# A change to a kernel

A Trainium2 kernel in raw Bass. Each change is traced through the code before it is run; then its result is given, and at the end why.

## The inputs

From the reference program:

~~~python
kernel_name = 'mk_gnn_preln_d2_gnn_r8_1206c7'
~~~

The reference program's inputs, by name, type and shape:

~~~text
x: float32 [12500, 256]
src: int32 [200000]
dst: int32 [200000]
edge_attr_16: float32 [200000, 16]
edge_attr_4: float32 [200000, 4]
L0_gnn_W_up0: float32 [64, 64]
L0_gnn_W_up1: float32 [64, 64]
L0_gnn_M1: float32 [16, 64]
L0_gnn_M2: float32 [64, 64]
L0_gnn_M3: float32 [64, 64]
L0_gnn_M4: float32 [64, 256]
L0_gnn_W_lin0: float32 [64, 64]
L0_gnn_W_lin1: float32 [64, 64]
L0_gnn_Wsc0: float32 [64, 64]
L0_gnn_Wsc1: float32 [64, 64]
L0_gnn_Wc0: float32 [64, 5]
L0_gnn_Wc1: float32 [64, 4]
L0_gnn_WB0: float32 [64, 64]
L0_gnn_WB1: float32 [64, 64]
L0_gnn_gamma0: float32 [64]
L0_gnn_beta0: float32 [64]
L0_gnn_gamma1: float32 [64]
L1_gnn_W1: float32 [256, 256]
L1_gnn_al1: float32 [4, 64]
L1_gnn_ar1: float32 [4, 64]
L1_gnn_b1: float32 [256]
L1_gnn_W2: float32 [256, 256]
L1_gnn_al2: float32 [4, 64]
L1_gnn_ar2: float32 [4, 64]
L1_gnn_b2: float32 [256]
~~~

## The kernel

This version passes the check below. Parts that the changes do not touch are left out, as marked.

~~~python
from contextlib import ExitStack
import numpy as np
import concourse.bass as bass
from concourse import mybir
F32, I32, BF16 = mybir.dt.float32, mybir.dt.int32, mybir.dt.bfloat16
ALU, ACT = mybir.AluOpType, mybir.ActivationFunctionType
X = mybir.AxisListType.X
P = 128
N, E, C, H, HID, R = 12500, 200000, 64, 4, 64, 16
D = 4 * C
NT = -(-N // P)
NP_ = NT * P
NPAIR = NT // 2
NQUAD = -(-NT // 4)
VALID = N - (NT - 1) * P
HALF = 4 * P
SBT = 32
SB = -(-E // (SBT * P))
T = SB * SBT
EP = T * P
TG = 14
TP = T // TG
CH = EP // P
# ... lines 24 to 30 stand in the diff
SPARE = 4
BIG = 1.0e30
SKIP = float(1 << 22)
EPS = 1e-5
assert FILLED > 0 and 0 < LAST <= SBT and EC <= EP and NT % 2 == 0 and T == TG * TP and EP == P * CH and T % 8 == 0 and SB % 2 == 1
class Signal:
    def __init__(self, sem, per=1, inc=1, ahead=0):
        self.sem, self.per, self.inc, self.base = sem, per, inc, ahead * per * inc
    def at(self, i, k=None, back=0):
        k = (self.per if k is None else k) - back * self.per
        return i * (self.per * self.inc) + (self.base + k * self.inc)
class Count:
    def __init__(self, sem):
        self.sem, self.n = sem, 0
# ... lines 45 to 48 left out
def bc(ap, dim, shape):
    return ap.unsqueeze(dim).to_broadcast(shape)
def col(ap, n):
    return bass.IndirectOffsetOnAxis(ap=ap[:, n:n + 1], axis=0)
# ... lines 53 to 58 left out
def program(nc, a, out):
    q = Shared()
    q.a, q.out, q.sems = a, out, []
    top = ExitStack()
    with top:
# ... lines 64 to 67 left out
        def sb(ctx, name, shape, dt=F32):
            return ctx.enter_context(nc.sbuf_tensor(unique(name), shape, dt))
        def pb(ctx, name, shape, dt=F32):
            return ctx.enter_context(nc.psum_tensor(unique(name), shape, dt))
        def sem(name):
            q.sems.append(nc.alloc_semaphore(name=unique(name)))
            return q.sems[-1]
        def dram(name, shape, dt=F32):
            return nc.dram_tensor(name, shape, dt, kind="Internal").ap()
        q.sb, q.pb, q.sem = sb, pb, sem
# ... lines 78 to 88 left out
        q.behind_d = dram("behind", (1 + P * P,))
        q.iota_f = sb(top, "iota_f", [P, P])
        q.ident = sb(top, "ident", [P, P])
        q.seg_add, q.seg_back, q.seg_mul = (sb(top, "seg_" + n, [P, SB * H * (SBT + 1)], BF16) for n in ("add", "back", "mul"))
        q.samep = sb(top, "samep", [P, CH])
        q.chunk_node, q.chunk_at, q.chunk_head, q.chunk_fix = (sb(top, "chunk_" + n, [P, 1], I32) for n in ("node", "at", "head", "fix"))
        q.chunk_link = sb(top, "chunk_link", [P, H])
        q.chunk_whole = sb(top, "chunk_whole", [H, P])
        q.head_idx = sb(top, "head_idx", [TP, TG], I32)
        q.fix_idx = sb(top, "fix_idx", [TP, TG], I32)
        q.row_idx = sb(top, "row_idx", [P, P], I32)
        q.first_idx = sb(top, "first_idx", [P, P], I32)
        q.unit = sb(top, "unit", [P, 2 * H])
        q.eps_c = sb(top, "eps_c", [P, 1])
        q.stat = sb(top, "stat", [P, 4])
        q.wl = sb(top, "wl", [P, 2, C])
        q.wbd, q.wsd = (sb(top, n, [P, 2, P]) for n in ("wbd", "wsd"))
        q.wc, q.gmm = sb(top, "wc", [P, 9]), sb(top, "gmm", [P, 3])
# ... lines 107 to 130 left out
def head(nc, q):
    a, sb, pb = q.a, q.sb, q.pb
    line = a["dst_line"]
    B, XB, EB = 3, 5, 4
    LAG = 6
    with ExitStack() as c:
        ii = sb(c, "ii", [P, P], I32)
        d, dp = sb(c, "d", [TP, TG, P], I32), sb(c, "dp", [TP, TG, 2], I32)
        same, pos, lp = (sb(c, n, [TP, TG, P]) for n in ("same", "pos", "lp"))
# ... lines 140 to 154 left out
        ps = [pb(c, f"ps_s{k}", [P, 4, P]) for k in range(2)]
        hist, pre = pb(c, "hist", [P, P]), pb(c, "pre", [P, 1])
        pT = [pb(c, f"pT{b}", [P, 2, 2 * P]) for b in range(2)]
        pU = [pb(c, f"pU{b}", [P, 2, D]) for b in range(2)]
# ... lines 159 to 168 left out
        own = Count(q.sem("hd_pool"))
        made = {"lay": []}
        lay = [(src, dst, g0) for src, dst in ((lp, q.lastpos), (same, q.whole)) for g0 in range(0, TG, 4)]
# ... lines 172 to 174 left out
        with nc.Block(no_gpsimd_drain=True) as block:
            @block.vector
            def _(eng):
                def flags():
                    n = dv.up(eng.memset(same[:, :, P - 1:P], 0.0))
                    eng.wait_ge(s_d, 32)
                    n = dv.up(eng.tensor_tensor(same[:, :, 0:P - 1], d[:, :, 0:P - 1], d[:, :, 1:P], ALU.is_equal))
# ... lines 182 to 190 left out
                    made["pos"] = dv.up(eng.tensor_scalar(pos[:, :, :], same[:, :, :], -1.0, 1.0, ALU.mult, ALU.add))
                    eng.wait_ge(dv.sem, k)
                    for j, v in enumerate((hi, lo)):
                        made["oh"] = dv.up(eng.tensor_tensor(oh[:, j, :, :], bc(v[:, :], 2, [TP, TG, P]),
                                                             bc(q.iota_f[:TP, :], 1, [TP, TG, P]), ALU.is_equal))
                    eng.wait_ge(dv.sem, made["pos"])
                    n = dv.up(eng.tensor_tensor(pos[:, :, :], pos[:, :, :], bc(q.iota_f[:TP, :], 1, [TP, TG, P]), ALU.mult))
                    eng.wait_ge(dv.sem, n)
                    made["lp"] = dv.up(eng.tensor_tensor_scan(flat(lp), flat(same), flat(pos), 0.0, ALU.mult, ALU.add))
                def counts():
# ... lines 201 to 210 left out
                    made["whole"] = dv.up(eng.tensor_copy(same[:, :, :], bc(wh[:, :], 2, [TP, TG, P])))
# ... lines 212 to 251 left out
                def before(i):
                    here = slice(2 * i, 2 * i + 2)
# ... lines 254 to 258 left out
                    n = dv.up(eng.tensor_tensor(le[:, i % 2, :, :], ends[i % EB][:, :, :], bc(q.node_id[:, here], 2, [P, 2, P]), ALU.is_le))
# ... lines 260 to 272 left out
                for i in range(NPAIR):
# ... lines 274 to 282 left out
                    for j in range(compared(i - 1), compared(i)):
                        before(j)
                eng.wait_ge(dv.sem, made["lay"][-1])
            @block.gpsimd
            def _(eng):
                eng.iota(ii[:, :], pattern=[[1, P]], base=0, channel_multiplier=0).then_inc(s_io, 1)
                n = own.up(eng.memset(q.ident[:, :], 0.0))
                eng.wait_ge(own.sem, n)
# ... lines 291 to 293 left out
                eng.wait_ge(own.sem, n)
                eng.affine_select(out=q.upper[:, :], in_=q.upper[:, :], compare_op=ALU.is_gt, fill=0.0, base=0,
                                  pattern=[[1, P]], channel_multiplier=-1).then_inc(s_up, 1)
                eng.iota(fi_i[:, :], pattern=[[TP * P, TG]], base=0, channel_multiplier=P).then_inc(s_fi, 1)
                eng.iota(q.chunk_at[:, :], pattern=[[1, 1]], base=-1, channel_multiplier=CE)
                eng.iota(q.node_id[:, :], pattern=[[P, P]], base=0, channel_multiplier=1).then_inc(s_nid, 1)
# ... lines 300 to 302 left out
                for i in range(NPAIR):
                    if i >= EB:
                        eng.wait_ge(s_le, i - EB + 1)
                    for k in range(2):
                        eng.indirect_dma_start(out=ends[i % EB][:, k, :], out_offset=None, in_=a["dst_rows"],
                                               in_offset=col(q.cut_idx, 2 * i + k)).then_inc(s_end[i % EB], 16)
# ... lines 309 to 346 left out
            def _(eng):
# ... lines 348 to 358 left out
                def laid(n):
                    src, dst, g0 = lay[n]
                    eng.wait_ge(dv.sem, max(made["lp"] if src is lp else made["whole"], made["lay"][n - 2] if n > 1 else 0))
# ... lines 362 to 391 left out
            def _(eng):
# ... lines 393 to 397 left out
                for i in range(NPAIR + 1):
# ... lines 399 to 408 left out
                    if i > 0:
# ... lines 410 to 413 left out
                        eng.activation(up[p % B][:, :, :], pU[p % 2][:, :, :], ACT.Copy).then_inc(s_row, 1)
def layer0_edges(nc, q):
    a, sb, pb = q.a, q.sb, q.pb
    B = 4
    K = 2 * B
    BOTH = 3
    with ExitStack() as c:
# ... lines 421 to 423 left out
        at = sb(c, "at", [4 * R, 2, HALF])
        sh = sb(c, "sh", [P, B, 8, 4])
        gb = sb(c, "gb", [P, B, 8, 5, C])
# ... lines 427 to 439 left out
        s_at = [Signal(q.sem(f"at{m}"), inc=16, ahead=1) for m in range(2)]
        s_sh = [Signal(q.sem(f"sh{g}"), inc=16) for g in range(B)]
        s_g = [Signal(q.sem(f"g{k}"), per=4, inc=16) for k in range(K)]
        s_mm = Signal(q.sem("mm"), per=6)
        s_si = Signal(q.sem("si"), per=6)
        s_mm.base = s_si.base = 4
        s_pt = Signal(q.sem("pt"), per=K)
        s_ts = Signal(q.sem("ts"), per=K)
        s_sq = Signal(q.sem("sq"), per=K)
        s_sel = Signal(q.sem("sel"), per=K, ahead=1)
        s_use = Signal(q.sem("use"), per=K, ahead=1)
        s_msg = Signal(q.sem("msg"), per=K, ahead=1)
        s_sum = Signal(q.sem("sum"), per=K, ahead=1)
        s_ev = Signal(q.sem("ev"), per=K, ahead=1)
        s_st = [Signal(q.sem(f"st{k}"), per=2, inc=16, ahead=1) for k in range(4)]
        dv = Signal(q.sem("dv"), per=4 * K, ahead=1)
# ... lines 456 to 466 left out
        with nc.Block() as block:
            @block.sync
            def _(eng):
                for s in s_st:
                    eng.sem_inc(s.sem, s.base)
# ... lines 472 to 475 left out
                def body(i, last):
                    for k in range(1, K + 1):
                        eng.wait_ge(s_ev.sem, s_ev.at(i, k - 1))
                        eng.nop(nofuse=True)
                        eng.dma_start(out_v[i * K + (k - 1), :, :, :], ost[:, (k - 1) % 4, :, :]).then_inc(s_st[(k - 1) % 4].sem, 16)
                        if k in (4, 8) and not last:
                            eng.wait_ge(s_mm.sem, s_mm.at(i, radial[k]))
                            eng.nop(nofuse=True)
                            features(i + 2, k // 4 - 1)
                        if k % 2 == 0 and not last:
                            eng.wait_ge(s_msg.sem, s_msg.at(i, k))
                            eng.nop(nofuse=True)
                            harmonics(i + 1, group(k))
# ... lines 489 to 499 left out
                for m, done in ((0, 1), (1, 4)):
                    eng.wait_ge(s_mm.sem, done)
                    features(1, m)
                over(eng, body)
                eng.wait_ge(s_ev.sem, s_ev.at(SB - 1, K))
                eng.dma_start(out_v[SB * K, :, :, :], ost[:, K % 4, :, :]).then_inc(s_st[K % 4].sem, 16)
                eng.wait_ge(s_st[0].sem, s_st[0].at(SB - 1) + 16)
                for s in s_st[1:]:
                    eng.wait_ge(s.sem, s.at(SB - 1))
                for m in range(2):
                    eng.wait_ge(s_at[m].sem, 16 * (SB + 1))
            @block.gpsimd
            def _(eng):
                def body(i, last):
                    for k in range(1, K + 1):
                        eng.wait_ge(s_use.sem, s_use.at(i, k, back=1))
                        eng.nop(nofuse=True)
                        for j in range(filled(last, k)):
                            eng.indirect_dma_start(out=gb[:, group(k), half(k) + j, 0:4, :].rearrange("p a c -> p (a c)"), out_offset=None,
                                                   in_=q.table0[:, :],
                                                   in_offset=bass.IndirectOffsetOnAxis(ap=q.src[:, (i * K + k - 1) * 4 + j:(i * K + k - 1) * 4 + j + 1], axis=0)).then_inc(s_g[k - 1].sem, 16)
# ... lines 521 to 523 left out
            def _(eng):
                eng.sem_inc(s_sum.sem, s_sum.base - 1)
# ... lines 526 to 539 left out
                def sums(i, k):
# ... lines 541 to 547 left out
                    ins.then_inc(s_sum.sem, 1)
# ... lines 549 to 558 left out
                def body(i, last):
                    for k in range(1, K + 1):
                        if not (last and k == K):
                            eng.wait_ge(s_use.sem, s_use.at(i, k - 1))
                            if k in (4, 8):
                                eng.wait_ge(s_si.sem, s_si.at(i, radial[k] - 1))
                            eng.nop(nofuse=True)
                            paths(k + 1)
                        sums(i, k - 1)
                        if k in radial and not (last and k > 2):
                            eng.wait_ge(s_si.sem, s_si.at(i, radial[k] - 1))
                            if k in (4, 8):
                                m = k // 4 - 1
                                eng.wait_ge(s_at[m].sem, s_at[m].at(i, 1))
                                eng.nop(nofuse=True)
                                first_layer(m)
                            else:
                                eng.nop(nofuse=True)
                                next_layer((k - 1) % 4)
# ... lines 578 to 580 left out
            def _(eng):
                eng.sem_inc(s_ev.sem, s_ev.base - 1)
                eng.sem_inc(s_sel.sem, s_sel.base)
# ... lines 584 to 591 left out
                def choose(i, k):
                    eng.wait_ge(s_sq.sem, s_sq.at(i, k))
                    eng.wait_ge(s_sum.sem, s_sum.at(i, k - 4))
# ... lines 595 to 601 left out
                def evac(i, k):
                    eng.wait_ge(s_sum.sem, s_sum.at(i, k))
                    eng.wait_ge(s_st[k % 4].sem, s_st[k % 4].at(i, k // 4))
                    eng.activation(ost[:, k % 4, :, :], po[:, :, :], ACT.Copy).then_inc(s_ev.sem, 1)
# ... lines 606 to 612 left out
                def body(i, last):
                    for k in range(1, K + 1):
                        if not (last and k == K):
                            if k % 2 == 0:
                                eng.wait_ge(s_sh[group(k + 1)].sem, s_sh[group(k + 1)].at(i + k // K))
                            scaled(i, k + 1)
                        choose(i, k)
                        if not (last and k == K):
                            squares(i, k + 1)
                        evac(i, k - 1)
                        if k in radial and not (last and k > 2):
                            eng.wait_ge(s_mm.sem, s_mm.at(i, radial[k]))
                            silu({0: r[0][:, :, :], 1: r[1][:, :, :], 2: r3[:, 1 - pair(k), :, :]}[k % 4])
# ... lines 626 to 628 left out
            def _(eng):
                eng.sem_inc(s_use.sem, s_use.base - 1)
                eng.memset(m1[:, :], 0.0)
                eng.memset(m23[:, :, :], 0.0).then_inc(s_wz, 1)
                eng.sem_inc(dv.sem, dv.base - 3)
# ... lines 634 to 637 left out
                eng.sem_inc(s_msg.sem, s_msg.base - 1)
                eng.wait_ge(s_w, 160)
                eng.tensor_scalar(m4[:, 3 * C:D], m4[:, 3 * C:D], float(np.float32(1.0) / np.sqrt(np.float32(3.0))), None, ALU.mult).then_inc(s_m4, 1)
# ... lines 641 to 646 left out
                def dot_products(i, k, last):
                    rows, factors = tiles(k)
                    n = filled(last, k)
                    if n > 0:
                        eng.wait_ge(s_g[k - 1].sem, s_g[k - 1].at(i, n))
# ... lines 652 to 659 left out
                def body(i, last):
                    for k in range(1, K + 1):
                        b, n = k % 4, 4 * (k - 1)
                        ahead = not (last and k == K)
                        j, up = (k + 1, 0) if k < K else (1, 1)
                        rows, factors = tiles(k)
                        x0, x1 = rows[:, :, 0, :], rows[:, :, 1:4, :]
                        s1 = bc(factors[:, :, 1:4], 3, [P, 4, 3, C])
                        w = pt[k % 2][:, :, :].rearrange("p t (a c) -> p t a c", c=C)
                        both = parts[:, b:b + 5:4, :, 0, :].rearrange("p s t c -> p t s c")
                        eng.wait_ge(s_ts.sem, s_ts.at(i, k))
                        eng.tensor_tensor(w[:, :, 1, :], x0, w[:, :, 1, :], ALU.mult).then_inc(dv.sem, 1)
                        total(i, k - 1)
                        eng.wait_ge(s_sum.sem, s_sum.at(i, k - 4))
                        eng.wait_ge(dv.sem, dv.at(i, n + 1))
                        eng.tensor_tensor(msg[:, b, :, 1:4, :], bc(w[:, :, 1, :], 2, [P, 4, 3, C]), s1, ALU.mult)
                        if ahead:
                            dot_products(i + up, j, last).then_inc(dv.sem, 1)
                        eng.tensor_tensor(tmp[:, b, :, 1:4, :], x1, bc(w[:, :, 2, :], 2, [P, 4, 3, C]), ALU.mult)
                        if ahead:
                            eng.wait_ge(dv.sem, dv.at(i, n + 2))
                            dot_first(j).then_inc(dv.sem, 1)
                        eng.wait_ge(dv.sem, dv.at(i, n))
                        eng.tensor_tensor(both, rows[:, :, 0::4, :], w[:, :, 0::3, :], ALU.mult).then_inc(s_use.sem, 1)
                        if ahead:
                            eng.wait_ge(dv.sem, dv.at(i, n + 3))
                            dot_second(j).then_inc(dv.sem, 1)
# ... lines 687 to 693 left out
def stitch(nc, q):
    a, sb, pb = q.a, q.sb, q.pb
    CK, W = T // 4, SBT + 1
    with ExitStack() as c:
# ... lines 698 to 704 left out
        first, base, after = (sb(c, n, [P, 1]) for n in ("first", "base", "after"))
# ... lines 706 to 722 left out
        with nc.Block(no_gpsimd_drain=True) as block:
# ... lines 724 to 745 left out
            def _(eng):
# ... lines 747 to 749 left out
                def segments(n):
                    if n == 0:
# ... lines 752 to 758 left out
                        eng.tensor_tensor(q.samep[:, 0:CE], c0[:, :], c1[:, :], ALU.is_equal).then_inc(s_seg, 1)
# ... lines 760 to 766 left out
                    elif n == 4:
                        eng.tensor_copy(base[:, :], q.chunk_at[:, :])
                        eng.tensor_scalar(after[:, :], q.samep[:, 0:1], -SKIP, SKIP, ALU.mult, ALU.add)
                        eng.tensor_tensor_scan(lead[:, 1:], q.samep[:, 1:CE], q.samep[:, 1:CE], 1.0, ALU.mult, ALU.mult).then_inc(s_seg, 1)
                    elif n == 5:
                        eng.wait_ge(s_seg, 2)
                        eng.tensor_tensor(q.chunk_link[:, :], q.samep[:, 0:1].to_broadcast([P, H]), lead[:, CE - 1:CE].to_broadcast([P, H]), ALU.mult)
                        eng.tensor_reduce(first[:, :], lead[:, :], X, ALU.add).then_inc(s_seg, 1)
# ... lines 775 to 808 left out
                def carried(x, j):
                    ts = slice(x * CK, (x + 1) * CK)
# ... lines 811 to 814 left out
                    first = 0.0 if x == 0 else cb[:, j, x * CK:x * CK + 1]
# ... lines 816 to 819 left out
                def joined(x, gs):
                    src = ps[(len(pairs) + x) % 2][:TP, :, :]
                    rows = hd[:, gs[0]:gs[-1] + 1, 0:D]
# ... lines 823 to 825 left out
                    eng.tensor_tensor(rows, rows, src.rearrange("p (g j) c -> p g (j c)", j=2), ALU.add).then_inc(s_fin, 1)
# ... lines 827 to 840 left out
            def _(eng):
# ... lines 842 to 851 left out
                def back(x, gs):
# ... lines 853 to 870 left out
            def _(eng):
                def tails_across(x, gs):
                    eng.wait_ge(s_in, x + 1)
                    eng.activation(tT[:, :, across(gs)].rearrange("p j (g t) -> p g j t", t=TP),
                                   ps[x % 2][:, :, 0:TP].rearrange("p (g j) t -> p g j t", j=2), ACT.Copy).then_inc(s_tev, 1)
# ... lines 876 to 882 left out
            def _(eng):
                for g in range(TG):
                    eng.indirect_dma_start(out=hd[:, g, :], out_offset=None, in_=q.sums0_x, element_offset=q.spare,
                                           in_offset=col(q.head_idx, g)).then_inc(s_hd, 16)
# ... lines 887 to 892 left out
def chunk_stitch(nc, q, name):
    sb, pb = q.sb, q.pb
    with ExitStack() as c:
# ... lines 896 to 905 left out
        s_tl, s_hd, s_fix, s_max, s_cm, s_cmT, s_fac, s_exp, s_row, s_dif = (
            q.sem(f"{name}_{n}") for n in ("tl", "hd", "fix", "max", "cm", "cmT", "fac", "exp", "row", "dif"))
# ... lines 908 to 912 left out
        with nc.Block(no_gpsimd_drain=True) as block:
# ... lines 914 to 917 left out
            def _(eng):
                eng.indirect_dma_start(out=hd[:, :], out_offset=None, in_=q.sums1_x, in_offset=col(q.chunk_head, 0)).then_inc(s_hd, 16)
# ... lines 920 to 924 left out
            def _(eng):
# ... lines 926 to 948 left out
                eng.tensor_tensor(by_head(tl[:, 0:D]), by_head(tl[:, 0:D]), bc(rows4[:, AL, :], 2, [P, H, C]), ALU.mult).then_inc(s_tl2, 1)
# ... lines 950 to 991 left out
            def _(eng):
# ... lines 993 to 999 left out
                eng.activation(tT[:, :, :], pt[:, D:2 * D].rearrange("p (j e) -> p j e", j=2), ACT.Copy).then_inc(s_tev, 1)
def tiles_of(g):
    return range(4 * g, min(4 * g + 4, NT))
def layer0_update(nc, q):
    a, sb, pb = q.a, q.sb, q.pb
    RB = 3
    with ExitStack() as c:
# ... lines 1007 to 1009 left out
        rows = q.x
# ... lines 1011 to 1023 left out
        s_row, s_hs = ([q.sem(f"up_{n}{b}") for b in range(RB)] for n in ("row", "hs"))
# ... lines 1025 to 1030 left out
        with nc.Block() as block:
            @block.sync
            def _(eng):
                def load(g):
                    w = width(g)
                    for k in range(2):
                        n0 = 4 * g * P + k * w
                        for h in range(2):
                            eng.dma_start(hs[g % RB][half(k), h::2, 0:w], q.hT_d[half(h), :, n0:n0 + w]).then_inc(s_hs[g % RB], 16)
# ... lines 1040 to 1056 left out
            def _(eng):
                for g in range(NQUAD):
                    if g >= RB:
                        eng.wait_ge(s_pG, g - RB + 1)
                    for x, t in enumerate(tiles_of(g)):
                        eng.indirect_dma_start(out=rows[g % RB][:, x, :], out_offset=None, in_=q.sums0_x, element_offset=q.spare,
                                               in_offset=col(q.row_idx, t)).then_inc(s_row[g % RB], 16)
            @block.vector
            def _(eng):
# ... lines 1066 to 1103 left out
                def scores(k):
# ... lines 1105 to 1108 left out
                    for j, y in enumerate((pp, rr)):
                        eng.tensor_reduce(q.we[:, j, D + k * H:D + (k + 1) * H], y[:, :].rearrange("p (h c) -> p h c", c=C), X, ALU.add).then_inc(s_we, 1)
# ... lines 1111 to 1178 left out
            def _(eng):
                def across(g):
# ... lines 1181 to 1184 left out
                    eng.activation(gT[g % 2][:, :, 0:n], pG[:, :, 0:n], ACT.Copy).then_inc(s_gT, 1)
# ... lines 1186 to 1192 left out
                def results(g):
# ... lines 1194 to 1202 left out
                    eng.activation(q.oT[:, g, :, 0:w], pO[:, :, 0:w], ACT.Copy).then_inc(s_o, 1)
# ... lines 1204 to 1213 left out
def layer0_norm_and_gat_nodes(nc, q):
    a, sb, pb = q.a, q.sb, q.pb
    B = 3
    with ExitStack() as c:
# ... lines 1218 to 1235 left out
        with nc.Block(no_gpsimd_drain=True) as block:
# ... lines 1237 to 1268 left out
            def _(eng):
# ... lines 1270 to 1295 left out
                def results(g):
# ... lines 1297 to 1303 left out
                    eng.tensor_tensor(f[g % 2][:, 0:m, :], pF[:, 0:m, 0:GR], bc(bias[:, :], 1, [P, m, GR]), ALU.add).then_inc(s_f, 1)
# ... lines 1305 to 1310 left out
            def _(eng):
                def back(g):
# ... lines 1313 to 1335 left out
                for g in range(NQUAD + 2):
                    if g < NQUAD:
                        back(g)
# ... lines 1339 to 1343 left out
            def _(eng):
                def normed(g):
# ... lines 1346 to 1348 left out
                    eng.activation(o[:, 1:4, :], o[:, 1:4, :], ACT.Copy, scale=q.stat[:, 2:3]).then_inc(s_n, 1)
# ... lines 1350 to 1366 left out
def gat_output(nc, q, n):
    a, sb, pb = q.a, q.sb, q.pb
    B, F = 4, 3
    with ExitStack() as c:
        rows = [sb(c, f"rows{b}", [P, 4, GR]) for b in range(B)]
        v = [sb(c, f"v{b}", [P, 4, D]) for b in range(B)]
        XB = n
        ex = [pb(c, f"ex{b}", [P, 4, D]) for b in range(XB)]
# ... lines 1375 to 1379 left out
        moved = lambda g, m: 16 * sum(size(y) for y in range(g % m, g + 1, m))
        times = lambda g, m: g // m + 1
        if n == 1:
# ... lines 1383 to 1388 left out
            pZ = pb(c, "pZ", [P, 2, 4 * P])
            pF = pb(c, "pF", [P, 4, 512])
            s_w, s_we, s_pZ, s_h, s_pF, s_f = (q.sem(f"o{n}_" + y) for y in ("w", "we", "pZ", "h", "pF", "f"))
            s_tab, s_sc = ([q.sem(f"o{n}_{y}{b}") for b in range(F)] for y in ("tab", "sc"))
        else:
            rd = pb(c, "rd", [P, 2, 4, H])
            x1 = [sb(c, f"x1{b}", [P, 4, D]) for b in range(B)]
            s_x1, s_out = ([q.sem(f"o{n}_{y}{b}") for b in range(B)] for y in ("x1", "out"))
        with nc.Block(no_gpsimd_drain=n == 1) as block:
            @block.sync
            def _(eng):
                if n == 1:
                    eng.dma_start(bias[:, 0:D], a["L1_gnn_b2"].partition_broadcast(P)).then_inc(s_w, 16)
                    eng.dma_start(we[:, :, 0:D], a["L1_gnn_W2"].rearrange("(j p) c -> p j c", p=P)).then_inc(s_w, 16)
                    for k, y in enumerate(("al", "ar")):
# ... lines 1404 to 1421 left out
            def _(eng):
                def gather(g):
                    if g >= B:
                        eng.wait_ge(s_v, g - B + 1)
                    for i, t in enumerate(tiles_of(g)):
                        eng.indirect_dma_start(out=rows[g % B][:, i, :], out_offset=None, in_=q.sums1_x,
                                               in_offset=col(q.row_idx, t)).then_inc(s_row[g % B], 16)
                def scatter(g):
                    eng.wait_ge(s_f, g + 1)
                    for i, t in enumerate(tiles_of(g)):
                        eng.indirect_dma_start(out=q.er_start, out_offset=col(q.first_idx, t), in_=f[g % F][:, i, FR:GR],
# ... lines 1433 to 1446 left out
            def _(eng):
                def scaled(g):
                    m, r, o = size(g), rows[g % B], v[g % B]
# ... lines 1450 to 1459 left out
                    eng.tensor_tensor(o[:, 0:m, :].rearrange("p t (h c) -> p t h c", c=C), r[:, 0:m, 0:D].rearrange("p t (h c) -> p t h c", c=C),
                                      bc(w, 3, [P, m, H, C]), ALU.mult).then_inc(s_v, 1)
                def elu(g):
# ... lines 1463 to 1466 left out
                    else:
# ... lines 1468 to 1470 left out
                        eng.tensor_tensor(o[:, 0:m, 0:C], e[:, 0:m, 0:C], x1[g % B][:, 0:m, 0:C], ALU.add)
                        u, y = (z[:, 0:m, C:D].rearrange("p t (c x) -> p t c x", x=3) for z in (o, e))
                        eng.tensor_tensor(u, y, x1[g % B][:, 0:m, C:D].rearrange("p t (x c) -> p t c x", c=C), ALU.add).then_inc(s_u, 1)
                if n == 1:
                    eng.memset(bias[:, D:], 0.0)
                    eng.wait_ge(s_w, 64)
                    for k in range(2):
                        m = dv.up(eng.tensor_tensor(wt[:, :, :], we[:, :, 0:D], bc(alr[:, k, :], 1, [P, 2, D]), ALU.mult))
                        eng.wait_ge(dv.sem, m)
                        eng.tensor_reduce(we[:, :, D + k * H:D + (k + 1) * H],
                                          wt[:, :, :].rearrange("p j (h c) -> p j h c", c=C), X, ALU.add).then_inc(s_we, 1)
                        eng.wait_ge(s_we, k + 1)
                def results(g):
# ... lines 1484 to 1488 left out
                    eng.tensor_tensor(f[g % F][:, 0:m, :], pF[:, 0:m, 0:GR], bc(bias[:, :], 1, [P, m, GR]), ALU.add).then_inc(s_f, 1)
# ... lines 1490 to 1498 left out
            def _(eng):
# ... lines 1500 to 1507 left out
                def across(g):
# ... lines 1509 to 1512 left out
                    eng.activation(hT[g % 2][:, :, 0:m], pZ[:, :, 0:m], ACT.Copy).then_inc(s_h, 1)
# ... lines 1514 to 1518 left out
            if n == 1:
                @block.tensor
                def _(eng):
# ... lines 1522 to 1529 left out
                    def features(g):
                        eng.wait_ge(s_h, g + 1)
                        if g > 0:
                            eng.wait_ge(s_f, g)
                        for i in range(size(g)):
                            for j in range(2):
                                ins = eng.matmul(pF[:, i, 0:GR], hT[g % 2][:, j, i * P:(i + 1) * P], we[:, j, :], start=j == 0, stop=j == 1)
                        ins.then_inc(s_pF, 1)
                    eng.wait_ge(s_we, 2)
                    for g in range(NQUAD + 1):
                        if g > 0:
                            features(g - 1)
                        if g < NQUAD:
# ... lines 1543 to 1549 stand in the diff
    with ExitStack() as c:
        held = sb(c, f"held{n}", [P, H, CE])
        ini = sb(c, f"ini{n}", [P, H])
        ix = sb(c, f"ix_g{n}", [P, CE], I32)
        gb = sb(c, f"gb_g{n}", [P, B, SBT, GR])
# ... lines 1555 to 1561 stand in the diff
        nm = lambda x: f"{x}_g{n}"
        s_ini, s_ch, s_held, s_none = (q.sem(nm(x)) for x in ("ini", "ch", "held", "none"))
        s_ix = [q.sem(nm(f"ix{x}")) for x in range(2)]
        s_g = [Signal(q.sem(nm(f"g{p}")), per=SBT, inc=16) for p in range(B)]
        s_ge = [q.sem(nm(f"ge{x}")) for x in range(len(ENDS))]
        s_d = Signal(q.sem(nm("d")))
# ... lines 1568 to 1581 stand in the diff
        with nc.Block(no_gpsimd_drain=True) as block:
            @block.sync
            def _(eng):
                def body(s, p):
                    eng.wait_ge(s_seg.sem, s_seg.at(s))
                    eng.wait_ge(s_sum.sem, s_sum.at(s))
# ... lines 1588 to 1595 stand in the diff
                for x, ts in enumerate((slice(0, SBT), slice(SBT, CE))):
                    eng.dma_start(ix[:, ts], a["src_chunks"][:, ts]).then_inc(s_ix[x], 16)
                eng.dma_start(ch, q.er_start[0:EC, :].rearrange("(p e) h -> p (e h)", p=P)).then_inc(s_ch, 16)
                eng.dma_start(q.sums1_x[EC:, 0:D], a[f"L1_gnn_b{n}"].unsqueeze(0).to_broadcast([EP + 1 - EC, D])).then_inc(s_none, 16)
                eng.dma_start(q.sums1_x[EC:EP, D:GR].rearrange("(p r) c -> p r c", p=P), bc(q.unit[:, :], 1, [P, (EP - EC) // P, GR - D])).then_inc(s_none, 16)
                eng.dma_start(q.sums1_x[EP:, D:GR], q.unit[0:1, :]).then_inc(s_none, 16)
                for s in range(SB - 2):
                    body(s, s % B)
                for x, e in enumerate(ENDS):
                    end(x, *e)
                for p in range(B):
                    eng.wait_ge(s_st[p].sem, s_st[p].base + 16 * (sum(1 for s in range(SB - 2) if s % B == p)
                                                                 + sum(len(stores(x, t0, t1)) for x, (s, t0, t1) in enumerate(ENDS) if s % B == p)))
                eng.wait_ge(s_none, 48)
            @block.gpsimd
            def _(eng):
                def rows(s, j, p, signal):
                    eng.indirect_dma_start(out=gb[:, p, j, 0:FR], out_offset=None, in_=q.table1[:, :],
                                           in_offset=bass.IndirectOffsetOnAxis(ap=ix[:, s * SBT + j:s * SBT + j + 1], axis=0)).then_inc(signal, 16)
                def free(s, i, p):
                    if p == B - 1:
                        eng.wait_ge(s_held, H * SPANS)
# ... lines 1618 to 1624 stand in the diff
                    for j in range(SBT):
                        rows(s, j, s % B, s_g[s % B].sem)
                for x, (s, t0, t1) in enumerate(ENDS):
                    if t0 == 0:
                        free(s, s // B, s % B)
                    for j in range(t0, t1):
# ... lines 1631 to 1637 stand in the diff
                    eng.wait_ge(s_den.sem, s_den.at(s))
# ... lines 1639 to 1655 stand in the diff
                        nonlocal made
                        made += 1
                        ins.then_inc(s_dv, 1)
                        return made
                    def after(k):
                        eng.wait_ge(s_dv, k)
                    rows = gb[:, p, :, :]
                    here = bass.ds(first, m)
                    add_m, back_m, mul_m = masks
# ... lines 1665 to 1671 stand in the diff
                    eng.wait_ge(s_seg.sem, s_seg.at(s, back=1))
                    eng.tensor_copy(lead(ee), carry(mm_))
                    eng.wait_ge(*arrived)
                    k_el = own(eng.tensor_tensor(x, rows[:, t0:t1, D:FR].rearrange("p t h -> p h t"), held[:, :, here], ALU.add))
                    after(k_el)
                    k_el = own(eng.scalar_tensor_tensor(x, x, 0.2, x, ALU.mult, ALU.max))
                    after(k_el)
                    k_fs = own(eng.tensor_tensor_scan(line(fs, m), add_m, line(ee, m), -BIG, ALU.add, ALU.max))
                    after(k_fs)
                    k_mm = own(eng.tensor_tensor_scan(line(mm_, m)[:, ::-1], back_m, line(fs, m)[:, ::-1], -BIG, ALU.add, ALU.max))
# ... lines 1682 to 1713 stand in the diff
                    m = t1 - t0
                    add, back, mul = (y[:, :].rearrange("p (h t) -> p h t", h=H) for y in masks)
                    flags = q.samep[:, s * SBT + t0:s * SBT + t1]
                    eng.memset(add[:, :, 0:1], -BIG).then_inc(s_mask, 1)
                    eng.memset(back[:, :, 0:1], -BIG).then_inc(s_mask, 1)
                    eng.memset(mul[:, :, 0:1], 0.0).then_inc(s_mask, 1)
                    eng.tensor_copy(mul[:, :, 1:], bc(flags, 1, [P, H, m])).then_inc(s_mask, 1)
                    eng.tensor_scalar(add[:, :, 1:], bc(flags, 1, [P, H, m]), BIG, -BIG, ALU.mult, ALU.add).then_inc(s_mask, 1)
                    eng.tensor_scalar(back[:, :, 1:], bc(flags[:, ::-1], 1, [P, H, m]), BIG, -BIG, ALU.mult, ALU.add).then_inc(s_mask, 1)
                eng.wait_ge(s_ini, 16)
                eng.wait_ge(s_ch, 16)
                for x, e0 in enumerate(range(0, CE, SPAN)):
                    es = slice(e0, min(e0 + SPAN, CE))
                    for h in range(H):
                        first = ini[:, h:h + 1] if x == 0 else held[:, h, e0 - 1:e0]
                        if x > 0:
                            eng.wait_ge(s_held, (x - 1) * H + h + 1)
                        eng.tensor_tensor_scan(held[:, h, es], q.samep[:, es], ch.rearrange("p (e h) -> p e h", h=H)[:, es, h], first, ALU.mult, ALU.add).then_inc(s_held, 1)
                eng.wait_ge(s_held, H * SPANS)
# ... lines 1733 to 1750 stand in the diff
    from concourse import mybir as _mybir
    from concourse.bass_utils import run_bass_kernel_spmd as _run
    by_plane = lambda y: _np.concatenate([y[:, :C], y[:, C:].reshape(-1, C, 3).transpose(0, 2, 1).reshape(-1, 3 * C)], axis=1)
    x = by_plane(_np.asarray(inputs["x"]))
    src, dst = _np.asarray(inputs["src"]), _np.asarray(inputs["dst"])
    pad = EP - E
    srcp = _np.concatenate([src, _np.zeros(pad + SPARE * 1024, src.dtype)])
    dstp = _np.concatenate([dst, _np.full(pad, N, dst.dtype)])
    rbf = _np.concatenate([_np.asarray(inputs["edge_attr_16"]), _np.zeros((pad + SPARE * 1024, R), _np.float32)])
    sh = _np.concatenate([_np.asarray(inputs["edge_attr_4"]), _np.zeros((pad + SPARE * 1024, 4), _np.float32)])
    arrays = {
        "x": _np.concatenate([x, _np.zeros((NP_ - N, D), x.dtype)]),
        "src_tiles": srcp[:EP].reshape(T, P).T,
        "src_chunks": _np.concatenate([srcp[:EC].reshape(P, CE), _np.zeros((P, CH - CE + 2 * SBT), src.dtype)], axis=1),
# ... lines 1765 to 1780 left out
~~~

## The check

Each version is built for the chip and then run in the instruction-level simulator with its race detector on. The run must end, and the outputs must be finite and agree with the reference within bounds. A version can fail by a data race, a semaphore race, a deadlock, NaN or inf, wrong values, a read of memory that it has not written, or a refusal by the build. The simulator fills memory that was never written with NaN and refuses most reads of bytes that still belong to an earlier tile. The race detector takes semaphore waits and drains, with what follows from them, as order. Queue order serves between TensorE's matmuls and transposes, except in the row-tile case below; on another engine it does not order a compute instruction's write after an earlier compute instruction's read, whatever the distance. It also counts as data races, when nothing orders them, two engines on one PSUM bank and 32-partition quadrant, reads included; two matmuls from different row tiles of one tiling mode into one bank and quadrant; and two Pool instructions in which different Q7 cores both read or both write the same 16 partitions, the cores being counted from each operand's start partition. A wait on an engine's compute instruction covers its earlier compute instructions. Most reads of SBUF or PSUM bytes last written under another tensor's name are refused, padding included.

## Change 1, to the kernel above

~~~diff
--- before.py
+++ after.py
@@ -24,7 +24,7 @@
 CE = -(-E // P)
 EC = P * CE
 LAST = CE - (SB - 1) * SBT
-ENDS = [(SB - 2, 0, 16), (SB - 2, 16, SBT)] + [(SB - 1, t, min(t + m, LAST)) for t, m in ((0, 15), (15, 17)) if t < LAST]
+ENDS = [(SB - 2, 0, 16), (SB - 2, 16, SBT)] + [(SB - 1, t, min(t + m, LAST)) for t, m in ((0, 16), (16, 16)) if t < LAST]
 FILLED = min(8, CE - (T - 8))
 GR = D + 2 * H
 FR = D + H
@@ -1543,7 +1543,7 @@
                             turned(g)
 def gat_edges(nc, q, n):
     a, sb, pb = q.a, q.sb, q.pb
-    NQ, B, W = SBT // 4, 3, SBT + 1
+    NQ, B, W = SBT // 8, 3, SBT + 1
     LOOPS = (SB - 2) // B
     SPAN = 224
     SPANS = -(-CE // SPAN)
@@ -1555,7 +1555,10 @@
         ch = gb[:, B - 1, :, :].rearrange("p t f -> p (t f)")[:, 0:CE * H]
         ee, dn = (sb(c, f"{x}{n}", [P, H, W]) for x in ("ee", "dn"))
         fs, mm_, ww = (pb(c, f"{x}{n}", [P, H, W]) for x in ("fs", "mm_", "ww"))
-        wv = [pb(c, f"wv{k}_{n}", [P, 4, D]) for k in range(2)]
+        wv = pb(c, f"wv_{n}", [P, 8 * D])
+        tot = [sb(c, f"tot{k}_{n}", [P, 8 * D]) for k in range(2)]
+        going = [sb(c, f"going{k}_{n}", [P, 8 * D], BF16) for k in range(2)]
+        short = {m: sb(c, f"short{m}_{n}", [P, m * D], BF16) for m in sorted({(t1 - t0) % 8 for _, t0, t1 in ENDS} - {0})}
         same = sb(c, f"same_g{n}", [P, SBT])
         end_masks = [[sb(c, f"end_{y}{x}_{n}", [P, H * (t1 - t0 + 1)], BF16) for y in ("add", "back", "mul")] for x, (_, t0, t1) in enumerate(ENDS)]
         acc = sb(c, f"acc_g{n}", [P, D])
@@ -1568,14 +1571,19 @@
         s_w = Signal(q.sem(nm("w")))
         s_den = Signal(q.sem(nm("den")))
         s_seg = Signal(q.sem(nm("seg")), ahead=1)
-        s_sum = Signal(q.sem(nm("sum")), per=NQ, ahead=2)
+        s_sum = Signal(q.sem(nm("sum")), per=NQ, ahead=1)
+        s_scan = Signal(q.sem(nm("scan")), per=NQ, ahead=1)
+        s_go = Signal(q.sem(nm("go")), per=NQ)
+        s_col = q.sem(nm("col"))
         s_st = [Signal(q.sem(nm(f"st{p}")), inc=16, ahead=1) for p in range(B)]
         s_dv = q.sem(nm("dv"))
         s_mask = q.sem(nm("mask"))
         out_v = q.sums1.rearrange("(p e) c -> p e c", p=P)
-        quads = lambda t0, t1: [slice(t, min(t + 4, t1)) for t in range(t0, t1, 4)]
-        stores = lambda x, t0, t1: [(ts, k + 1) for k, ts in enumerate(quads(t0, t1))] if x == len(ENDS) - 1 else [(slice(t0, t1), len(quads(t0, t1)))]
-        summed = lambda x: s_sum.at(SB - 2, 0) + sum(len(quads(t0, t1)) for _, t0, t1 in ENDS[:x])
+        octs = lambda t0, t1: [slice(t, min(t + 8, t1)) for t in range(t0, t1, 8)]
+        stores = lambda x, t0, t1: [(ts, k + 1) for k, ts in enumerate(octs(t0, t1))] if x == len(ENDS) - 1 else [(slice(t0, t1), len(octs(t0, t1)))]
+        done = lambda x: sum(len(octs(t0, t1)) for _, t0, t1 in ENDS[:x])
+        summed = lambda x: s_sum.at(SB - 2, 0) + done(x)
+        by_row = lambda y, m: y[:, 0:m * D].rearrange("p (c t) -> p t c", t=m)
         line = lambda y, m: y[:, :, :].rearrange("p h t -> p (h t)")[:, 0:H * (m + 1)]
         heads = lambda y, m: line(y, m).rearrange("p (h t) -> p h t", h=H)
         assert SB % B == 1 and B == 3
@@ -1588,8 +1596,8 @@
                     eng.dma_start(out_v[:, s * SBT:(s + 1) * SBT, :], gb[:, p, :, :]).then_inc(s_st[p].sem, 16)
                 def end(x, s, t0, t1):
                     eng.wait_ge(s_seg.sem, s_seg.at(SB - 2 + x))
-                    for ts, done in stores(x, t0, t1):
-                        eng.wait_ge(s_sum.sem, summed(x) + done)
+                    for ts, last in stores(x, t0, t1):
+                        eng.wait_ge(s_sum.sem, summed(x) + last)
                         eng.dma_start(out_v[:, s * SBT + ts.start:s * SBT + ts.stop, :], gb[:, s % B, ts, :]).then_inc(s_st[s % B].sem, 16)
                 for s in s_st:
                     eng.sem_inc(s.sem, s.base)
@@ -1618,7 +1626,6 @@
                     if s < 2:
                         eng.wait_ge(s_ix[s], 16)
                     eng.wait_ge(s_st[p].sem, s_st[p].at(i, back=1))
-                    eng.wait_ge(s_sum.sem, s_sum.at(s, 1, back=2))
                 eng.indirect_dma_start(out=ini[:, :], out_offset=None, in_=q.er_d, in_offset=col(q.chunk_node, 0)).then_inc(s_ini, 16)
                 for s in range(SB - 2):
                     free(s, s // B, s % B)
@@ -1631,7 +1638,10 @@
                         rows(s, j, s % B, s_ge[x])
             @block.scalar
             def _(eng):
-                def body(s, p, t0, t1):
+                def spread(s, k, first, scanned):
+                    eng.wait_ge(s_scan.sem, scanned)
+                    eng.activation(going[k % 2][:, :].rearrange("p (c t) -> p c t", t=8)[:, :, 1:], bc(q.samep[:, bass.ds(first + 1, 7)], 1, [P, D, 7]), ACT.Copy).then_inc(s_go.sem, 1)
+                def body(s, p, t0, t1, before, ahead):
                     m = t1 - t0
                     eng.wait_ge(s_d.sem, s_d.at(s))
                     eng.activation(heads(ww, m), heads(ee, m), ACT.Exp).then_inc(s_w.sem, 1)
@@ -1639,17 +1649,29 @@
                     for k, y in enumerate((dn, mm_)):
                         ins = eng.activation(gb[:, p, t0:t1, D + k * H:D + (k + 1) * H], heads(y, m)[:, :, 1:].rearrange("p h t -> p t h"), ACT.Copy)
                     ins.then_inc(s_seg.sem, 1)
+                    for k, ts in enumerate(octs(t0, t1)):
+                        eng.wait_ge(s_scan.sem, before + k + 1)
+                        eng.activation(gb[:, p, ts, 0:D], by_row(tot[k % 2], ts.stop - ts.start), ACT.Copy).then_inc(s_sum.sem, 1)
+                        if ahead[k] is not None:
+                            spread(s, k, ahead[k], before + k + 1)
                 eng.sem_inc(s_seg.sem, s_seg.base)
+                eng.wait_ge(s_col, 1)
+                for k in range(2):
+                    spread(0, k, 8 * k, s_scan.base)
+                starts = lambda s: [(s * SBT + 8 * (k + 2)) for k in range(NQ)]
                 with eng.Fori(0, LOOPS) as i:
                     for p in range(B):
-                        body(i * B + p, p, 0, SBT)
+                        body(i * B + p, p, 0, SBT, s_scan.at(i * B + p, 0), starts(i * B + p))
                 for p in range(B - 1):
-                    body(LOOPS * B + p, p, 0, SBT)
+                    body(LOOPS * B + p, p, 0, SBT, s_scan.at(LOOPS * B + p, 0), starts(LOOPS * B + p))
+                pieces = [(s * SBT + ts.start, ts.stop - ts.start == 8) for s, t0, t1 in ENDS for ts in octs(t0, t1)] + 2 * [(0, False)]
                 for x, (s, t0, t1) in enumerate(ENDS):
-                    body(SB - 2 + x, s % B, t0, t1)
+                    n0 = done(x)
+                    body(SB - 2 + x, s % B, t0, t1, s_scan.at(SB - 2, 0) + n0,
+                         [pieces[n0 + k + 2][0] if pieces[n0 + k + 2][1] else None for k in range(len(octs(t0, t1)))])
             @block.vector
             def _(eng):
-                def body(s, p, t0, t1, first, masks, arrived, before, behind, m_before):
+                def body(s, p, t0, t1, first, masks, arrived, before, m_last, m_before, go):
                     m = t1 - t0
                     made = 0
                     def own(ins):
@@ -1665,7 +1687,7 @@
                     lead = lambda y: heads(y, m)[:, :, 0:1]
                     carry = lambda y: heads(y, m_before)[:, :, m_before:m_before + 1]
                     x = heads(ee, m)[:, :, 1:]
-                    eng.wait_ge(s_sum.sem, before)
+                    eng.wait_ge(s_scan.sem, before)
                     eng.nop(nofuse=True)
                     eng.sem_clear(s_dv)
                     eng.tensor_copy(same[:, 0:m], q.samep[:, here])
@@ -1682,32 +1704,48 @@
                     after(k_mm)
                     eng.tensor_tensor(heads(ee, m), heads(ee, m), heads(mm_, m), ALU.subtract).then_inc(s_d.sem, 1)
                     eng.wait_ge(s_w.sem, s_w.at(s))
+                    behind = by_row(tot[1], m_last)[:, m_last - 1, :]
                     eng.tensor_tensor(acc[:, :].rearrange("p (h c) -> p h c", c=C), behind.rearrange("p (h c) -> p h c", c=C),
                                       lead(ww).to_broadcast([P, H, C]), ALU.mult)
+                    blocks = octs(0, m)
                     def weighted(k):
-                        n = min(4, m - 4 * k)
-                        f = rows[:, t0 + 4 * k:t0 + 4 * k + n, 0:D].rearrange("p t (h c) -> p t h c", c=C)
-                        w = heads(ww, m)[:, :, 1 + 4 * k:1 + 4 * k + n].rearrange("p h t -> p t h")
-                        return eng.tensor_tensor(wv[k % 2][:, 0:n, :].rearrange("p t (h c) -> p t h c", c=C), f, bc(w, 3, [P, n, H, C]), ALU.mult)
+                        ts = blocks[k]
+                        n = ts.stop - ts.start
+                        f = rows[:, t0 + ts.start:t0 + ts.stop, 0:D].rearrange("p t (h c) -> p t h c", c=C)
+                        w = heads(ww, m)[:, :, 1 + ts.start:1 + ts.stop].rearrange("p h t -> p t h")
+                        return eng.tensor_tensor(by_row(wv, n).rearrange("p t (h c) -> p t h c", c=C), f, bc(w, 3, [P, n, H, C]), ALU.mult)
                     k_w = own(weighted(0))
                     after(k_w)
                     k_dn = own(eng.tensor_tensor(lead(ww), lead(ww), carry(dn), ALU.mult))
                     after(k_dn)
                     eng.tensor_tensor_scan(line(dn, m), mul_m, line(ww, m), 0.0, ALU.mult, ALU.add).then_inc(s_den.sem, 1)
-                    for t in range(m):
-                        k, j = divmod(t, 4)
-                        row = acc[:, :] if t == 0 else rows[:, t0 + t - 1, 0:D]
-                        eng.drain()
-                        ins = eng.scalar_tensor_tensor(rows[:, t0 + t, 0:D], row, same[:, t:t + 1], wv[k % 2][:, j, :], ALU.mult, ALU.add)
-                        if t == m - 1:
-                            ins.then_inc(s_sum.sem, min(2, len(quads(t0, t1))))
-                        if j == 0 and 4 * (k + 1) < m:
-                            if k == 0:
-                                weighted(1)
-                            else:
-                                weighted(k + 1).then_inc(s_sum.sem, 1)
-                eng.sem_inc(s_sum.sem, s_sum.base)
-                eng.memset(gb[:, B - 1, SBT - 1, 0:D], 0.0)
+                    for k, ts in enumerate(blocks):
+                        t, n = ts.start, ts.stop - ts.start
+                        row = acc[:, :] if k == 0 else by_row(tot[(k - 1) % 2], 8)[:, 7, :]
+                        top = by_row(wv, n)[:, 0, :]
+                        if k > 0:
+                            eng.wait_ge(s_scan.sem, before + k)
+                            after(k_w)
+                        k_s = own(eng.scalar_tensor_tensor(top, row, same[:, t:t + 1], top, ALU.mult, ALU.add))
+                        eng.wait_ge(s_sum.sem, before + k - 1)
+                        if n == 8:
+                            eng.wait_ge(s_go.sem, go + k + 1)
+                        after(k_s)
+                        mask = going[k % 2] if n == 8 else short[n]
+                        eng.tensor_tensor_scan(tot[k % 2][:, 0:n * D], mask[:, :], wv[:, 0:n * D], 0.0, ALU.mult, ALU.add).then_inc(s_scan.sem, 1)
+                        if k + 1 < len(blocks):
+                            k_w = own(weighted(k + 1))
+                for y in going:
+                    ins = eng.memset(y[:, :].rearrange("p (c t) -> p c t", t=8)[:, :, 0:1], 0.0)
+                ins.then_inc(s_col, 1)
+                for s, t0, t1 in ENDS:
+                    if (t1 - t0) % 8:
+                        m = (t1 - t0) % 8
+                        y = short[m][:, :].rearrange("p (c t) -> p c t", t=m)
+                        eng.memset(y[:, :, 0:1], 0.0).then_inc(s_mask, 1)
+                        eng.tensor_copy(y[:, :, 1:], bc(q.samep[:, s * SBT + t1 - m + 1:s * SBT + t1], 1, [P, D, m - 1])).then_inc(s_mask, 1)
+                eng.memset(tot[1][:, :], 0.0)
+                eng.sem_inc(s_scan.sem, s_scan.base)
                 eng.memset(dn[:, :, :], 0.0)
                 eng.memset(mm_[:, :, :], -BIG)
                 for masks, (s, t0, t1) in zip(end_masks, ENDS):
@@ -1733,18 +1771,19 @@
                 def whole(i, p):
                     s = i * B + p
                     body(s, p, 0, SBT, s * SBT, [y[:, bass.ds(s * (H * W), H * W)] for y in (q.seg_add, q.seg_back, q.seg_mul)],
-                         (s_g[p].sem, s_g[p].at(i)), s_sum.at(s, 0), gb[:, (p - 1) % B, SBT - 1, 0:D], SBT)
+                         (s_g[p].sem, s_g[p].at(i)), s_scan.at(s, 0), 8, SBT, s_go.at(s, 0))
                 with eng.Fori(0, LOOPS) as i:
                     for p in range(B):
                         whole(i, p)
                 for p in range(B - 1):
                     whole(LOOPS, p)
-                eng.wait_ge(s_mask, 6 * len(ENDS))
+                eng.wait_ge(s_mask, 6 * len(ENDS) + 2 * len(short))
                 for x, (s, t0, t1) in enumerate(ENDS):
                     p = s % B
                     body(SB - 2 + x, p, t0, t1, s * SBT + t0, [y[:, :] for y in end_masks[x]],
-                         (s_ge[x], 16 * (t1 - t0)), summed(x),
-                         gb[:, p, t0 - 1, 0:D] if t0 else gb[:, (p - 1) % B, SBT - 1, 0:D], ENDS[x - 1][2] - ENDS[x - 1][1] if x else SBT)
+                         (s_ge[x], 16 * (t1 - t0)), s_scan.at(SB - 2, 0) + done(x),
+                         8 - (-(ENDS[x - 1][2] - ENDS[x - 1][1])) % 8 if x else 8, ENDS[x - 1][2] - ENDS[x - 1][1] if x else SBT,
+                         s_go.at(SB - 2, 0) + sum(ts.stop - ts.start == 8 for _, u0, u1 in ENDS[:x] for ts in octs(u0, u1)))
 def kernel(**inputs):
     import numpy as _np
     import concourse.bacc as _bacc
~~~

### Trace

1. The diff, hunk by hunk.
- `ENDS`: last superblock split changes from 15/17 to 16/16.
- `NQ` goes from `SBT // 4` to `SBT // 8`.
- Buffers: PSUM `wv` becomes one `[P, 8 * D]`. SBUF gains `tot` x2, `going` x2 and `short`.
- Semaphores: `s_sum` gets `ahead=1`; `s_scan`, `s_go`, `s_col` are new; `quads` becomes `octs`; `done` and `by_row` are new.
- Sync `end`: loop name `done` becomes `last`.
- Pool `free`: the `s_sum` wait goes.
- Scalar: gains `spread` and the copies of `tot` into `gb`, which increment `s_sum`.
- Vector body: the per-row chain becomes one scan per block of 8; `before` now refers to `s_scan`.
- Vector setup: `eng.sem_inc(s_sum.sem, s_sum.base)` and the `gb` memset go; memsets of `going`, `short`, `tot[1]` and `sem_inc(s_scan.sem, s_scan.base)` come.
- Calls: new `before`, `m_last` and `go` arguments.

2. Constants. CE = 1563, SB = 49, LAST = 1563 - 1536 = 27. ENDS = (47,0,16), (47,16,32), (48,0,16), (48,16,27). Octs per entry are 2, 2, 2 and 2 (the last is 8 + 3), so `short` has only key 3. D = 256, FR = 260, GR = 264, NQ = 4, LOOPS = 47 // 3 = 15, and two whole superblocks follow the loop.

3. PSUM. Old `wv` was 2 x 4096 B; new `wv` is 8 x 256 x 4 = 8192 B, which is four banks again. Both its writer and its readers are on the vector engine. `tot` and `going` are SBUF, so the scalar copies put no new access on a PSUM bank. Every PSUM write is fp32.

4. SBUF, in bytes. In `gat_edges`: held 25008, ini 16, ix 6252, gb 101376, ee and dn 1056, tot 16384, going 8192, short 1536, same 128, end masks 3 x 408 + 288 = 1512, acc 1024. Sum: 162484. Printed top tensors: iota and ident 1024, seg 38808, samep 6272, chunk columns and link 32, chunk_whole 512, head and fix indices 112, row and first indices 1024, unit, eps and stat 52, wl 512, wbd and wsd 2048, wc and gmm 48. Sum: 50444. Together they make 212928. The Trainium skill gives about 208 KiB usable, 212992 B. That leaves 64 B before any alignment or tensors in lines left out, so a refusal over space is a real possibility. The printed lines neither close it nor prove it.

5. Signal arithmetic. `at(i, k)` is 4i + base + k, and `ahead=1` with per 4 gives base 4 for both `s_sum` and `s_scan`. `s_go` has base 0. Who supplies the bases? For `s_scan`: the vector's `eng.sem_inc(s_scan.sem, s_scan.base)`, so it starts at 4. For `s_seg`: scalar, as before. For `s_st`: sync. For `s_sum`: the removed vector line was its supplier, and no replacement shows. Does any other line supply it? The hunks and the printed lines cover `gat_edges` from 1543 through the calls without a gap. The only increment of `s_sum` left is `eng.activation(gb[:, p, ts, 0:D], ...).then_inc(s_sum.sem, 1)`.

6. First superblock, s = 0. Vector: `wait_ge(s_scan.sem, 4)` passes on the seed. `s_seg.at(0, back=1)` is met by its seed. The mask scans run, `s_d` rises, and scalar answers with exp on `s_w`. `weighted(0)` and the `dn` scan follow and raise `s_den`. Then block k = 0: the top row is corrected, and `eng.wait_ge(s_sum.sem, before + k - 1)` is 4 + 0 - 1 = 3.

7. Can `s_sum` reach 3 here? Scalar's two initial `spread` calls need `s_col` 1 and `s_scan` 4; both come, and they raise only `s_go`, to 2. The body then copies dn and mm_, raises `s_seg`, and reaches `eng.wait_ge(s_scan.sem, before + k + 1)` = 5. The value 5 needs the first `tensor_tensor_scan(tot[0]...)`, which stands behind the vector's wait for `s_sum` 3. `s_sum` is 0. Vector waits for scalar's copies and scalar waits for vector's first scan, a closed cycle. Sync and Pool do not raise `s_sum`; sync is itself at `s_sum.at(0)` = 8.

8. Cross-check by the last value. Copies over the whole run: 4 x 47 + 8 = 196. The last sync wait is `summed(3) + 2` = (4 x 47 + 4) + 6 + 2 = 200. The shortfall is exactly the missing base of 4, so the thresholds assume a seed. Could `s_sum` begin nonzero? `q.sem` only allocates it, and `s_seg` and `s_st` are seeded explicitly in this function, which shows that a signal with `ahead` needs its base supplied.

9. A middle trip, s = 5, as if seeded. `before` = 24; block 2 waits for `s_sum` 25, which means copy 0 has finished reading `tot[0]` before scan 2 overwrites it. For the mask, `s_go.at(5, 0) + 3` = 23 = 2 + 21, covering the spread placed after block 0. `spread` waits for the scan that read the old mask. These protocols are sound apart from the seed.

10. Other bytes. `behind` at s = 0 reads `tot[1]`, zeroed in setup. The leading mask column is zeroed before `s_col`. The `short[3]` copy reads samep 1561:1563, two columns, matching m - 1. The `s_mask` total is 24 + 2 = 26, equal to 6 x 4 + 2 x 1. The removed Pool wait on `s_sum` is covered by `s_st`: the slot's store waits for the copies, and the copies come after the reads of `rows`. Only the correction of the last block's top row touches `acc` or `tot`, and no later read of `gb` carries over.

11. Weighing. The hang at the first block of the first superblock is certain on every schedule, once the kernel builds. The SBUF total is close enough that a build refusal could come earlier, but that rests on lines left out and on allocator padding. The forecast is a deadlock between vector at `s_sum` 3 and scalar at `s_scan` 5.

Verdict before the run: it deadlocks (chance of passing: 4 in 100).

### Result

The version was refused by the build.

~~~text
AssertionError: ran out of SBUF while allocating tensor acc_g1_1 (dt.float32[128, 256]); need 1024B, have 320B (base=229024, top=229344)
  line 1817, in kernel: program(nc, a, out)
  line 128, in program: gat_edges(nc, q, n)
  line 1564, in gat_edges: acc = sb(c, f"acc_g{n}", [P, D])
  line 69, in sb: return ctx.enter_context(nc.sbuf_tensor(unique(name), shape, dt))
~~~

## Trying a fix

Two faults the trace found, plus a race. Step 4's space doubt is the refusal: `acc_g1_1` needs 1024B of the 320B from base=229024 to top=229344, 704B short. Steps 5 to 8 hold for the missing `s_sum` seed, which would show next. A repair must free 704B. `acc` can be the first D columns of `tot[0]`: the wait on `s_w` covers scalar's earlier copies, hence its last read of `tot[0]`, and scan 0 overwrites those columns only after `after(k_s)`. Scalar then seeds `s_sum`. Step 9 missed that the change leaves one `wv`: `own(weighted(k + 1))` rewrites what scan k reads, with only vector queue order between. Before it, the vector must wait for `s_scan` at `before + k + 1`.

~~~diff
--- before.py
+++ after.py
@@ -1562,5 +1562,5 @@
         same = sb(c, f"same_g{n}", [P, SBT])
         end_masks = [[sb(c, f"end_{y}{x}_{n}", [P, H * (t1 - t0 + 1)], BF16) for y in ("add", "back", "mul")] for x, (_, t0, t1) in enumerate(ENDS)]
-        acc = sb(c, f"acc_g{n}", [P, D])
+        acc = tot[0][:, 0:D]
         nm = lambda x: f"{x}_g{n}"
         s_ini, s_ch, s_held, s_none = (q.sem(nm(x)) for x in ("ini", "ch", "held", "none"))
@@ -1656,4 +1656,5 @@
                             spread(s, k, ahead[k], before + k + 1)
                 eng.sem_inc(s_seg.sem, s_seg.base)
+                eng.sem_inc(s_sum.sem, s_sum.base)
                 eng.wait_ge(s_col, 1)
                 for k in range(2):
@@ -1735,4 +1736,5 @@
                         eng.tensor_tensor_scan(tot[k % 2][:, 0:n * D], mask[:, :], wv[:, 0:n * D], 0.0, ALU.mult, ALU.add).then_inc(s_scan.sem, 1)
                         if k + 1 < len(blocks):
+                            eng.wait_ge(s_scan.sem, before + k + 1)
                             k_w = own(weighted(k + 1))
                 for y in going:
~~~

`acc` was the last SBUF allocation printed in `gat_edges`, so dropping its 1024B fits every tensor before it. The seed of 4 brings the last `s_sum` value to the awaited 200, and the new wait closes the overwrite of `wv`; scan k raises it without needing any later instruction. Risks: the three new semaphores per call against a total that is not printed, a hidden race around the masks, and the wide strided scans. A pass is more likely than not. Chance of passing: 73 in 100.

The patched version passed the check.

The run confirms that the three edits together pass; none was tested alone, and the patched version was not run on a chip. The patch cures the fault: `acc` takes no SBUF of its own, and `s_sum` is really seeded. The older `eng.wait_ge(s_scan.sem, before + k)` now adds nothing and could go. The feared semaphore total did not bind.

## Why change 1 failed

All SBUF tensors live at once must fit below the build's limit. The change adds `tot` 2 x 8192 B, `going` 2 x 4096 B and `short` 1536 B, 26112 B in all, while `wv` stays in PSUM and frees no SBUF. Before, the sums were built directly in `gb`, so none of this was needed.

Two rules stand behind the other edits, whose faults no run showed. A signal with `ahead` needs its base supplied; the removed vector line had done so. A write after a read on the vector queue needs a wait or a drain; two `wv` buffers and an `eng.drain()` before each row had given it.

On a chip. The build refuses this version, so no program exists and nothing reaches a chip.

The trace in hindsight. Step 4 formed the right raw sum, 212928 B, but took 212992 B as the limit and put no figure on the alignment and the left-out tensors that it named. It left the 64 B margin open, and step 11 ranked the hang first. The message's top less 16384 B, likely the descriptor scratch, is 212960 B, so the bare margin was at most 32 B. Those 32 B and the 704 B shortfall make 736 B beyond the bare sum, likely padding and tensors not printed.

The hang of steps 5 to 8 was real by the code but never reached, since the build refused the version.

Step 9's "These protocols are sound apart from the seed" holds for `tot` and the masks it names, but the trace missed the race on `wv`. That race was not run alone either. Step 10's "Only the correction of the last block's top row touches `acc` or `tot`" is false: the correction in every block reads one of them, `acc` for the first block and `tot` for each later one.

To carry over. When a change adds tens of kilobytes of SBUF and the bare sum lands within tens of bytes of the limit, allow for the padding of every small tensor and for tensors not shown, and rank a build refusal ahead of any run-time fault. When a scratch buffer becomes single, look for a wait or a drain between its last reader and its next writer, even on one engine other than TensorE.
